# A change to a kernel

A Trainium2 kernel in raw Bass for eight cores. Each change is traced through the code before it is run; then its result is given, and at the end why.

## The inputs

From the reference program:

~~~python
kernel_name = 'mk_seq_preln_d1_jaxref_1024_8058e7'
def setup_inputs(seed: int = 0):
    np.random.seed(seed)
    _w = jnp.asarray
    def _L0_attn_setup():
        import jax, jax.numpy as jnp
        import numpy as np
        import math
        HIDDEN = 1024
        HEADS = 16
        HEAD_DIM = HIDDEN // HEADS
        NUM_FEATURES = 64
        B, N = (4, 4096)
        def _feature_map(x, rf):
            proj = jnp.einsum('bhnd,fd->bhnf', x, rf) / jnp.sqrt(jnp.float32(NUM_FEATURES))
            norm = jnp.linalg.norm(x, axis=-1, keepdims=True)
            return jnp.exp(proj - norm)
        key = jax.random.key(seed)
        ks = jax.random.split(key, 5)
        x = jax.random.normal(ks[0], (B, N, HIDDEN), dtype=jnp.float32)
        w_qkv = jax.random.normal(ks[1], (3 * HIDDEN, HIDDEN), dtype=jnp.float32) / math.sqrt(HIDDEN)
        w_out = jax.random.normal(ks[2], (HIDDEN, HIDDEN), dtype=jnp.float32) / math.sqrt(HIDDEN)
        b_out = jnp.zeros((HIDDEN,), dtype=jnp.float32)
        random_features = jax.random.normal(ks[3], (NUM_FEATURES, HEAD_DIM), dtype=jnp.float32)
        return {'x': x, 'w_qkv': w_qkv, 'w_out': w_out, 'b_out': b_out, 'random_features': random_features}
    _L0_attn_in = _L0_attn_setup()
    def _L0_ffn_setup():
        import jax, jax.numpy as jnp
        import numpy as np
        HIDDEN = 1024
        INTER = 4096
        key = jax.random.key(seed)
        k1, k2, k3, k4, k5 = jax.random.split(key, 5)
        hidden_states = jax.random.normal(k1, (4, 2048, HIDDEN), dtype=jnp.float32)
        W1 = jax.random.normal(k2, (HIDDEN, INTER), dtype=jnp.float32) * (1.0 / np.sqrt(HIDDEN))
        b1 = jax.random.normal(k3, (INTER,), dtype=jnp.float32) * 0.02
        W2 = jax.random.normal(k4, (INTER, HIDDEN), dtype=jnp.float32) * (1.0 / np.sqrt(INTER))
        b2 = jax.random.normal(k5, (HIDDEN,), dtype=jnp.float32) * 0.02
        return {'hidden_states': hidden_states, 'W1': W1, 'b1': b1, 'W2': W2, 'b2': b2}
    _L0_ffn_in = _L0_ffn_setup()
    _d = {
        "L0_attn_x": _L0_attn_in["x"],
        "L0_attn_w_qkv": _L0_attn_in["w_qkv"],
        "L0_attn_w_out": _L0_attn_in["w_out"],
        "L0_attn_b_out": _L0_attn_in["b_out"],
        "L0_attn_random_features": _L0_attn_in["random_features"],
        "L0_ffn_W1": _L0_ffn_in["W1"],
        "L0_ffn_b1": _L0_ffn_in["b1"],
        "L0_ffn_W2": _L0_ffn_in["W2"],
        "L0_ffn_b2": _L0_ffn_in["b2"],
    }
    _x0 = _d["L0_attn_x"]
    _d["L0_attn_x"] = jax.random.normal(jax.random.fold_in(jax.random.key(seed), 1), (8, 2048, 1024), dtype=_x0.dtype)
    del _x0
    return _d
~~~

## The kernel

This version passes the check below. Parts that the changes do not touch are left out, as marked.

~~~python
import math
import numpy as np
from contextlib import ExitStack
import concourse.bass as bass
import concourse.mybir as mybir
from concourse.bass_utils import run_bass_kernel_spmd
F32 = mybir.dt.float32
BF16 = mybir.dt.bfloat16
AF = mybir.ActivationFunctionType
OP = mybir.AluOpType
NCORES = 8
D = 1024
T = 2048
INTER = 4096
C1 = 512
NC1 = T // C1
TH = 1024
NTH = T // TH
NG = 8
GI = INTER // NG
PE_SEMS = ("pe_sum", "pe_ssq", "pe_k", "pe_v", "pe_nk", "pe_kp", "pe_kv", "pe_ks", "pe_q", "pe_nq",
           "pe_qp", "pe_den", "pe_ex", "pe_m", "pe_out", "pe_f1", "pe_f2", "pe_st",
           "pe_avg", "pe_avq")
ACT_SEMS = ("act_mean", "act_lnv", "act_rstd", "act_k", "act_v", "act_nk", "act_nk2", "act_kp",
            "act_q", "act_qt", "act_e1", "act_e2", "act_e3", "act_sc", "act_kvb", "act_rr",
            "act_xb", "act_l2m", "act_l2v", "act_l2r", "act_h", "act_hi",
            "act_msq", "act_l2s", "act_l2q", "act_rl")
DVE_SEMS = ("dve_init", "dve_zero", "dve_xsq", "dve_msq", "dve_var", "dve_sub", "dve_u", "dve_ksq",
            "dve_kpre", "dve_kvs", "dve_ssb", "dve_qsq", "dve_den", "dve_qn", "dve_m",
            "dve_x2", "dve_l2q", "dve_l2v", "dve_l2s", "dve_u2", "dve_acc", "dve_o", "dve_lo")
DMA_SEMS = ("d_bias", "d_x0a", "d_x0b", "d_wka", "d_wkb", "d_obk", "d_obq", "d_rf", "d_wva", "d_wvb", "d_x1", "d_x2",
            "d_x3", "d_expf", "d_wq", "d_wo", "d_xr0", "d_xr1", "d_xr2", "d_xr3", "d_w1a", "d_w1b",
            "d_w2a", "d_w2b", "d_o0", "d_o1", "d_o2")
def build_nc():
    nc = bass.Bass("TRN2", target_bir_lowering=False)
    xT = nc.dram_tensor("xT", [D, T], F32, kind="ExternalInput").ap()
    wqkvT = nc.dram_tensor("wqkvT", [D, 3 * D], F32, kind="ExternalInput").ap()
    woutT = nc.dram_tensor("woutT", [D, D], F32, kind="ExternalInput").ap()
    w1 = nc.dram_tensor("w1", [D, INTER], F32, kind="ExternalInput").ap()
    w2 = nc.dram_tensor("w2", [INTER, D], F32, kind="ExternalInput").ap()
    rf2 = nc.dram_tensor("rf2", [128, 128], F32, kind="ExternalInput").ap()
    obk = nc.dram_tensor("obk", [128, 128], F32, kind="ExternalInput").ap()
    expf_h = nc.dram_tensor("expf", [128, 1024], F32, kind="ExternalInput").ap()
    obq_h = nc.dram_tensor("obq", [128, 64], F32, kind="ExternalInput").ap()
    bout_h = nc.dram_tensor("bout", [128, 8], F32, kind="ExternalInput").ap()
    b1_h = nc.dram_tensor("b1", [128, 32], F32, kind="ExternalInput").ap()
    b2_h = nc.dram_tensor("b2", [128, 8], F32, kind="ExternalInput").ap()
    outT = nc.dram_tensor("outT", [D, T], F32, kind="ExternalOutput").ap()
    xT_r = xT.rearrange("(dc p) t -> p dc t", p=128)
    wqkvT_r = wqkvT.rearrange("(dc p) o -> p dc o", p=128)
    woutT_r = woutT.rearrange("(dc p) o -> p dc o", p=128)
    w1_r = w1.rearrange("(dc p) i -> p dc i", p=128)
    w2_r = w2.rearrange("(ic p) o -> p ic o", p=128)
    outT_r = outT.rearrange("(j p) t -> p j t", p=128)
    with ExitStack() as es:
        S = {n: es.enter_context(nc.semaphore(n))
             for n in PE_SEMS + ACT_SEMS + DVE_SEMS + DMA_SEMS}
        def sbuf(n, sh, dt, stack=es):
            return stack.enter_context(nc.sbuf_tensor(n, sh, dt))
        cst = sbuf("cst", [128, 8], F32)
        bout = sbuf("bout_sb", [128, 8], F32)
        b1s = sbuf("b1_sb", [128, 32], F32)
        b2s = sbuf("b2_sb", [128, 8], F32)
        rf2b = sbuf("rf2_bf", [128, 128], BF16)
        obkb = sbuf("obk_bf", [128, 128], BF16)
        ones = sbuf("ones_bf", [128, 128], BF16)
# ... lines 67 to 73 left out
        kvb = sbuf("KV_bf", [128, 1024], BF16)
        ssb = sbuf("s_sb", [128, 8], F32)
        scols = sbuf("s_cols", [128, 256], BF16)
        nrmk = sbuf("nrmk", [128, 64], F32)
        nrmk2 = sbuf("nrmk2", [128, 64], F32)
        Mt = [sbuf(f"Mt{i}", [128, C1], BF16) for i in range(2)]
        Rt = [sbuf(f"Rt{i}", [128, C1], BF16) for i in range(2)]
        Vt = sbuf("Vt", [128, C1], F32)
        msq = sbuf("msq", [128, C1], F32)
# ... lines 83 to 86 left out
        U = sbuf("u", [128, 8 * T], BF16)
        qt = sbuf("qt_sb", [128, 8 * T], BF16)
        wqb = sbuf("wq_bf", [128, 8 * D], BF16)
        h_sb = wqb
# ... lines 91 to 102 left out
        x2 = sbuf("x2_sb", [128, 8 * T], F32)
# ... lines 104 to 108 left out
        ostg = [sbuf(f"ostg{i}", [128, TH], F32) for i in range(3)]
        PA = es.enter_context(nc.psum_tensor("PA", [128, 1024], F32))
        PB = es.enter_context(nc.psum_tensor("PB", [128, 1024], F32))
        PC = es.enter_context(nc.psum_tensor("PC", [128, 1024], F32))
        PD = es.enter_context(nc.psum_tensor("PD", [128, 1024], F32))
        def half(ps, k):
            return ps[:, 512 * k:512 * k + 512]
        A0, A1 = half(PA, 0), half(PA, 1)
        B0, B1 = half(PB, 0), half(PB, 1)
        K0, K1 = half(PC, 0), half(PC, 1)
        D0, D1 = half(PD, 0), half(PD, 1)
        BIG = [A0, A1]
        PROJ = [K0, K1]
        EXP = [B0, B1]
        def out_bank(c, j):
            return [A0, A1][j % 2] if c == 0 else [A0, A1, K0, K1][j % 4]
        W1g = [qt[:, 0:4096], qt[:, 4096:8192]]
        W2g = [qt[:, 8192:12288], qt[:, 12288:16384]]
        def cols8(ap):
            return ap.rearrange("p (j t) -> p j t", j=8)
        def piece(buf, c, k, n=1):
            return buf[:, c * 4096 + k * C1:c * 4096 + (k + n) * C1]
        def blk(buf, k, n=1):
            return buf[:, k * C1:(k + n) * C1]
        def u_done(c):
            return 8 + 2 * c
        def value_part(c, k):
            return (k % 4, k // 4) if c == 0 else (k // 2, k % 2)
        N_TABLE = 15
        N_INIT = 23
        def pe_prog(t):
            def mm(out, lhsT, rhs, k, n):
                return t.matmul(out, lhsT, rhs, start=k == 0, stop=k == n - 1)
            def ln1_first():
                t.wait_ge(S["dve_init"], N_INIT)
                for dc in range(8):
                    if dc % 4 == 0:
                        t.wait_ge(S["d_x0a" if dc == 0 else "d_x0b"], 16)
                    i = mm(D0, ones[:], blk(xst[0], dc), dc, 8)
                i.then_inc(S["pe_sum"], 1)
                for dc in range(8):
                    if dc % 4 == 0:
                        t.wait_ge(S["dve_xsq"], 1 + dc // 4)
                    i = mm(D1, ones[:], piece(U, 0, dc), dc, 8)
                i.then_inc(S["pe_ssq"], 1)
            def sums(x, x2):
                for i, src in enumerate((x, x2)):
                    for k in range(8):
                        a, g = divmod(k, 4)
                        m = t.matmul(D0[32 * g:32 * g + 32, :], sel[i][:], src(k),
                                     start=i == 0 and a == 0, stop=i == 1 and a == 1)
                return m
            def averages(n):
                t.wait_ge(S["act_hi"], n)
                t.wait_ge(S["dve_lo"], n)
                for i, bank in enumerate((D0, D1)):
                    t.matmul(bank, avg[i][:], part[0][:], start=True, stop=False)
                    m = t.matmul(bank, avg[i][:], part[1][:], start=False, stop=True)
                    m.then_inc(S["pe_avg" if i == 0 else "pe_avq"], 1)
            def ln1_sums(c):
                t.wait_ge(S[f"d_x{c}"], 16)
                t.wait_ge(S["act_mean"], c)
                t.wait_ge(S["act_nk"], 1 if c < 3 else 2)
                t.wait_ge(S["dve_xsq"], 2 * c + 2)
                sums(lambda k: blk(xst[c % 2], k), lambda k: piece(U, c, k)).then_inc(S["pe_st"], 1)
            def ln1_averages(c):
                t.wait_ge(S["dve_var"], c)
                if c > 1:
                    t.wait_ge(S["dve_ssb"], c - 1)
                averages(c)
            def key_group(c, j):
                n = 8 * c + j
                if n == 0:
                    t.wait_ge(S["d_wka"], 16)
                elif n == 4:
                    t.wait_ge(S["d_wkb"], 16)
                if n >= 2:
                    t.wait_ge(S["act_k"], n - 1)
                for dc in range(8):
                    if j == 0:
                        if c == 0:
                            t.wait_ge(S["dve_u"], dc + 1)
                        elif dc % 4 == 0:
                            t.wait_ge(S["dve_u"], u_done(c) - 1 + dc // 4)
                    i = mm(BIG[j % 2], wkb[:, dc * D + j * 128:dc * D + (j + 1) * 128],
                           piece(U, c, dc), dc, 8)
                i.then_inc(S["pe_k"], 1)
            def value_group(c, k):
                n = 8 * c + k
                s4, r = value_part(c, k)
                if n == 0:
                    t.wait_ge(S["d_wva"], 16)
                elif n == 4:
                    t.wait_ge(S["d_wvb"], 16)
                if k >= 2:
                    t.wait_ge(S["act_v"], n - 1)
                elif c > 0:
                    t.wait_ge(S["dve_kvs"], c)
                for dc in range(8):
                    i = mm(EXP[k % 2],
                           U[:, c * 4096 + dc * C1 + s4 * 128:c * 4096 + dc * C1 + (s4 + 1) * 128],
                           wvb[:, dc * D + r * 512:dc * D + (r + 1) * 512], dc, 8)
                i.then_inc(S["pe_v"], 1)
            def key_norms(c):
                if c == 0:
                    t.wait_ge(S["d_obk"], 16)
                t.wait_ge(S["dve_ksq"], 8 * c + 8)
                t.wait_ge(S["act_mean"], min(c + 2, NC1) if c > 0 else 1)
                if c > 0:
                    t.wait_ge(S["act_nk"], c)
                for s4 in range(4):
                    for j in range(8):
                        i = mm(D0[:, s4 * 16:(s4 + 1) * 16],
                               sqb[:, j * C1 + s4 * 128:j * C1 + (s4 + 1) * 128],
                               obkb[:, 16 * j:16 * (j + 1)], j, 8)
                i.then_inc(S["pe_nk"], 1)
            def key_features(c, s4):
                n = 4 * c + s4
                if n == 0:
                    t.wait_ge(S["d_rf"], 16)
                else:
                    t.wait_ge(S["dve_kpre"], n)
                for p in range(8):
                    i = t.matmul(PC[:, p * 128:(p + 1) * 128],
                                 k_c[:, p * C1 + s4 * 128:p * C1 + (s4 + 1) * 128],
                                 rf2b[:], start=True, stop=True)
                i.then_inc(S["pe_kp"], 1)
# ... lines 236 to 346 left out
            def ln2_averages(i):
                if i == 0:
                    t.wait_ge(S["dve_den"], NC1)
                else:
                    t.wait_ge(S["dve_l2v"], i)
                averages(NC1 + i)
# ... lines 353 to 373 left out
            def ffn_down(gp, th):
# ... lines 375 to 378 left out
                for j in range(8):
# ... lines 380 to 383 left out
                    elif n == 1:
                        t.wait_ge(S["act_l2s"], NC1)
                        t.wait_ge(S["dve_l2v"], NC1)
                    elif n - 1 <= 48:
                        t.wait_ge(S["dve_acc"], n - 1)
                    else:
                        t.wait_ge(S["dve_o"], n - 1 - 48)
                    for icg in range(8):
                        if j == 0 and icg in (0, 7):
                            t.wait_ge(S["act_h"], b0 + (7 if icg == 0 else 8))
                        for r in range(2):
                            m = mm(half(ps, r),
# ... lines 396 to 400 left out
            for c in range(NC1):
# ... lines 402 to 410 left out
                for k in range(8):
                    value_group(c, k)
                    if k == 1:
                        key_norms(c)
                    if k % 2 == 1:
                        key_features(c, k // 2)
                    if c == 0 and k == 3:
                        ln1_sums(1)
                    if c == 0 and k == 5:
                        ln1_averages(1)
            for s in range(8):
                for j in range(8):
# ... lines 423 to 462 left out
        def act_prog(s):
            def sums_copy(n):
                s.wait_ge(S["pe_st"], n)
                s.copy(out=part[0][:], in_=D0).then_inc(S["act_hi"], 1)
            def mean(c):
                if c == 0:
                    s.wait_ge(S["pe_sum"], 1)
                    s.mul(Mt[0][:], D0, cst[:, 0:1]).then_inc(S["act_mean"], 1)
                else:
                    s.wait_ge(S["pe_avg"], c)
                    s.copy(out=Mt[c % 2][:], in_=D0).then_inc(S["act_mean"], 1)
            def rstd(c):
                s.wait_ge(S["dve_var"], c + 1)
                s.activation(out=msq[:], in_=Vt[:], func=AF.Ln,
                             bias=cst[:, 1:2]).then_inc(S["act_lnv"], 1)
                s.wait_ge(S["act_lnv"], c + 1)
                if c >= 2:
                    s.wait_ge(S["dve_u"], u_done(c - 2))
                s.activation(out=Rt[c % 2][:], in_=msq[:], func=AF.Exp,
                             scale=cst[:, 5:6]).then_inc(S["act_rstd"], 1)
            def key_copy(c, j):
                s.wait_ge(S["pe_k"], 8 * c + j + 1)
                if c > 0 and j == 0:
                    s.wait_ge(S["pe_kp"], 4 * c)
                    s.wait_ge(S["dve_ksq"], 8 * c)
                s.copy(out=blk(k_c, j), in_=BIG[j % 2]).then_inc(S["act_k"], 1)
            def value_copy(c, k):
                s4, r = value_part(c, k)
                s.wait_ge(S["pe_v"], 8 * c + k + 1)
                if c > 0 and k == 0:
                    s.wait_ge(S["pe_kv"], c)
                s.copy(out=v_c[:, s4 * D + r * 512:s4 * D + (r + 1) * 512],
                       in_=EXP[k % 2]).then_inc(S["act_v"], 1)
            def key_norms(c):
                s.wait_ge(S["pe_nk"], c + 1)
                s.activation(out=nrmk[:], in_=D0[:, 0:64], func=AF.Ln).then_inc(S["act_nk"], 1)
                s.wait_ge(S["act_nk"], c + 1)
                if c > 0:
                    s.wait_ge(S["dve_kpre"], 4 * c)
                s.activation(out=nrmk2[:], in_=nrmk[:], func=AF.Exp,
                             scale=cst[:, 4:5]).then_inc(S["act_nk2"], 1)
            def key_exp(c, s4):
                s.wait_ge(S["dve_kpre"], 4 * c + s4 + 1)
                if c > 0 and s4 == 0:
                    s.wait_ge(S["pe_ks"], c)
                s.activation(out=kp_c[:, s4 * D:(s4 + 1) * D], in_=kpre[s4 % 2][:],
                             func=AF.Exp).then_inc(S["act_kp"], 1)
            def query_copy(c, j):
                s.wait_ge(S["pe_q"], 8 * c + j + 1)
                if c > 0:
                    s.wait_ge(S["pe_qp"], 8 * (c - 1) + j + 1)
                    if j == 0:
                        s.wait_ge(S["dve_qsq"], 8 * c)
                s.copy(out=blk(q_c, j), in_=BIG[j % 2]).then_inc(S["act_q"], 1)
            def query_exp(c, p):
                s.wait_ge(S["pe_qp"], 8 * c + p + 1)
                s.activation(out=piece(qt, c, p), in_=PROJ[p % 2], func=AF.Exp,
                             scale=cst[:, 2:3]).then_inc(S["act_qt"], 1)
# ... lines 521 to 556 left out
            def ln2_square(i, j):
                s.wait_ge(S["dve_x2"], 8 * i + j + 1)
                s.activation(out=piece(U, i, j), in_=piece(x2, i, j),
                             func=AF.Square).then_inc(S["act_l2q"], 1)
            def ln2_mean(i):
                s.wait_ge(S["pe_avg"], NC1 + i)
                if i >= 2:
                    s.wait_ge(S["dve_l2s"], 2 * (i - 2) + 2)
                s.copy(out=Mt[i % 2][:], in_=D0).then_inc(S["act_l2m"], 1)
                s.activation(out=msq[:], in_=D0, func=AF.Square).then_inc(S["act_l2s"], 1)
            def ln2_rstd(i):
# ... lines 568 to 573 left out
                s.activation(out=Rt[i % 2][:], in_=msq[:], func=AF.Exp,
                             scale=cst[:, 5:6]).then_inc(S["act_l2r"], 1)
            s.wait_ge(S["dve_init"], N_INIT)
            mean(0)
            rstd(0)
            for c in range(NC1):
                for j in range(8):
                    key_copy(c, j)
# ... lines 582 to 589 left out
                key_norms(c)
                value_copy(c, 2)
                key_exp(c, 0)
                value_copy(c, 3)
                if c == 0:
                    sums_copy(1)
                value_copy(c, 4)
                key_exp(c, 1)
                value_copy(c, 5)
                if c == 0:
                    mean(1)
                    rstd(1)
                value_copy(c, 6)
                key_exp(c, 2)
                value_copy(c, 7)
                key_exp(c, 3)
# ... lines 606 to 661 left out
        def dve_prog(v):
            def init(ap, val):
                v.memset(ap, val).then_inc(S["dve_init"], 1)
            def x_square(c):
                v.wait_ge(S[f"d_x{c}"], 16)
                for h in range(2):
                    a = blk(xst[c % 2], 4 * h, 4)
                    v.tensor_mul(piece(U, c, 4 * h, 4), a, a).then_inc(S["dve_xsq"], 1)
            def sums_rest(n):
                v.wait_ge(S["pe_st"], n)
                v.wait_ge(S["act_hi"], n)
                v.tensor_sub(part[1][:], D0, part[0][:]).then_inc(S["dve_lo"], 1)
            def mean_square(c):
                v.wait_ge(S["act_mean"], c + 1)
                if c > 0:
                    v.wait_ge(S["act_rstd"], c)
                v.tensor_mul(msq[:], Mt[c % 2][:], Mt[c % 2][:]).then_inc(S["dve_msq"], 1)
            def variance(c):
                v.wait_ge(S["dve_msq"], c + 1)
                if c == 0:
                    v.wait_ge(S["pe_ssq"], 1)
                    v.scalar_tensor_tensor(out=Vt[:], in0=D1, scalar=cst[:, 0:1], in1=msq[:],
                                           op0=OP.mult, op1=OP.subtract).then_inc(S["dve_var"], 1)
                else:
                    v.wait_ge(S["pe_avq"], c)
                    v.tensor_sub(Vt[:], D1, msq[:]).then_inc(S["dve_var"], 1)
            def center(c):
                for h in range(2):
                    a = cols8(blk(xst[c % 2], 0, 8))[:, 4 * h:4 * h + 4]
                    v.tensor_sub(a, a, Mt[c % 2][:, None, :].broadcast_to(
                        [128, 4, C1])).then_inc(S["dve_sub"], 1)
# ... lines 693 to 700 left out
            def key_square(c, j):
                v.wait_ge(S["act_k"], 8 * c + j + 1)
                if c > 0 and j == 0:
                    v.wait_ge(S["pe_nk"], c)
                v.tensor_mul(blk(sqb, j), blk(k_c, j), blk(k_c, j)).then_inc(S["dve_ksq"], 1)
            def key_exponent(c, s4):
                v.wait_ge(S["pe_kp"], 4 * c + s4 + 1)
                v.wait_ge(S["act_nk2"], c + 1)
                if 4 * c + s4 >= 2:
                    v.wait_ge(S["act_kp"], 4 * c + s4 - 1)
                v.scalar_tensor_tensor(
                    out=kpre[s4 % 2].ap().rearrange("p (a b f) -> p a b f", a=8, b=2),
                    in0=PC.ap().rearrange("p (a b f) -> p a b f", a=8, b=2),
                    scalar=cst[:, 2:3],
                    in1=nrmk2[:, s4 * 16:(s4 + 1) * 16].rearrange(
                        "p (a b) -> p a b", a=8)[:, :, :, None].broadcast_to([128, 8, 2, 64]),
                    op0=OP.mult, op1=OP.subtract).then_inc(S["dve_kpre"], 1)
# ... lines 718 to 738 left out
            def fold_copy(p):
                v.wait_ge(S["pe_m"], p + 1)
                v.tensor_copy(out=Mb[:, p * D:(p + 1) * D], in_=PB[:]).then_inc(S["dve_m"], 1)
            def denom(c):
                v.wait_ge(S["pe_den"], c + 1)
                v.wait_ge(S["act_e3"], c + 1)
                if c > 0:
                    v.wait_ge(S["act_rr"], c)
                v.tensor_add(rD[:], D1, rE[c % 2][:]).then_inc(S["dve_den"], 1)
            def normalise(c, p):
                v.wait_ge(S["pe_ex"], 8 * c + p + 1)
                v.tensor_mul(piece(qt, c, p), EXP[p % 2], piece(qt, c, p)).then_inc(S["dve_qn"], 1)
            def residual(c, j):
                v.wait_ge(S["pe_out"], 8 * c + j + 1)
                if j == 0:
                    v.wait_ge(S[f"d_xr{c}"], 16)
                v.scalar_tensor_tensor(out=piece(x2, c, j), in0=out_bank(c, j),
                                       scalar=bout[:, j:j + 1], in1=piece(x2, c, j),
                                       op0=OP.add, op1=OP.add).then_inc(S["dve_x2"], 1)
            def ln2_square(h):
                v.wait_ge(S["act_xb"], 4 * h + 4)
                a = blk(xb2[0], 4 * h, 4)
                v.tensor_mul(piece(U, 0, 4 * h, 4), a, a).then_inc(S["dve_l2q"], 1)
            def ln2_variance(i):
                v.wait_ge(S["pe_avq"], NC1 + i)
                v.wait_ge(S["act_l2s"], i + 1)
                if i > 0:
                    v.wait_ge(S["act_l2r"], i)
                v.tensor_sub(Vt[:], D1, msq[:]).then_inc(S["dve_l2v"], 1)
            def ln2_center(i, h):
                a = cols8(blk(xb2[i % 2], 0, 8))[:, 4 * h:4 * h + 4]
                v.wait_ge(S["act_l2m"], i + 1)
                v.tensor_sub(a, a, Mt[i % 2][:, None, :].broadcast_to(
                    [128, 4, C1])).then_inc(S["dve_l2s"], 1)
# ... lines 773 to 788 left out
            init(avg[1][:], 1.0 / 16384.0)
            v.wait_ge(S["dve_init"], N_TABLE)
            for g in range(4):
                init(avg[0][32 * g:32 * g + 16, :], 1.0 / 16384.0)
                init(avg[1][32 * g:32 * g + 16, :], 0.0)
            for h in range(2):
                v.wait_ge(S["d_x0a" if h == 0 else "d_x0b"], 16)
                a = blk(xst[0], 4 * h, 4)
                v.tensor_mul(piece(U, 0, 4 * h, 4), a, a).then_inc(S["dve_xsq"], 1)
            v.wait_ge(S["dve_init"], N_INIT)
            mean_square(0)
            variance(0)
            v.wait_ge(S["dve_xsq"], 2)
            for dc in range(8):
                v.tensor_sub(blk(xst[0], dc), blk(xst[0], dc), Mt[0][:]).then_inc(S["dve_sub"], 1)
            v.wait_ge(S["act_rstd"], 1)
            for dc in range(8):
                v.wait_ge(S["dve_sub"], dc + 1)
                v.tensor_mul(piece(U, 0, dc), blk(xst[0], dc), Rt[0][:]).then_inc(S["dve_u"], 1)
            v.memset(kvb[:], 0.0).then_inc(S["dve_zero"], 1)
            v.memset(scols[:], 0.0).then_inc(S["dve_zero"], 1)
            for j in range(8):
                key_square(0, j)
            key_exponent(0, 0)
            x_square(1)
            key_exponent(0, 1)
            sums_rest(1)
            mean_square(1)
# ... lines 817 to 889 left out
            for gp in range(NG // 2):
                for th in range(NTH):
                    for j in range(8):
                        n = 16 * gp + 8 * th + j
                        ps = (PC if j % 2 == 0 else PD).ap().rearrange("p (c t) -> p c t", c=2)
                        xs = x2v[:, 2 * th:2 * th + 2, j, :]
                        v.wait_ge(S["pe_f2"], n + 1)
                        if gp == 0 and j == 0:
                            v.wait_ge(S["dve_x2"], 16 * th + 16)
                            v.wait_ge(S["act_xb"], 16 * th + 16)
                        elif gp > 0:
                            v.wait_ge(S["dve_acc"], n - 15)
                        if gp < NG // 2 - 1:
                            v.tensor_add(xs, xs, ps).then_inc(S["dve_acc"], 1)
                        else:
# ... lines 905 to 907 left out
                            v.scalar_tensor_tensor(
                                out=ostg[k % 3].ap().rearrange("p (c t) -> p c t", c=2), in0=ps,
                                scalar=b2s[:, j:j + 1], in1=xs,
                                op0=OP.add, op1=OP.add).then_inc(S["dve_o"], 1)
        def pool_prog(g):
            def load(out, in_, sem):
                g.dma_start(out=out, in_=in_).then_inc(S[sem], 16)
            x0v = cols8(xst[0].ap())
            load(x0v[:, 0:4], xT_r[:, 0:4, 0:C1], "d_x0a")
            load(x0v[:, 4:8], xT_r[:, 4:8, 0:C1], "d_x0b")
            load(cols8(wkb.ap())[:, :, 0:512], wqkvT_r[:, :, 1024:1536], "d_wka")
            load(cols8(wkb.ap())[:, :, 512:1024], wqkvT_r[:, :, 1536:2048], "d_wkb")
            load(obkb[:], obk, "d_obk")
            load(obqb[:], obq_h, "d_obq")
            load(rf2b[:], rf2, "d_rf")
            load(cols8(wvb.ap())[:, :, 0:512], wqkvT_r[:, :, 2048:2560], "d_wva")
            load(cols8(wvb.ap())[:, :, 512:1024], wqkvT_r[:, :, 2560:3072], "d_wvb")
            load(cols8(xst[1].ap()), xT_r[:, :, C1:2 * C1], "d_x1")
            load(expfb[:], expf_h, "d_expf")
            g.wait_ge(S["dve_u"], u_done(0))
            g.wait_ge(S["pe_sum"], 1)
            load(cols8(xst[0].ap()), xT_r[:, :, 2 * C1:3 * C1], "d_x2")
            load(cols8(wqb.ap()), wqkvT_r[:, :, 0:1024], "d_wq")
            g.wait_ge(S["dve_u"], u_done(1))
            g.wait_ge(S["pe_st"], 1)
            load(cols8(xst[1].ap()), xT_r[:, :, 3 * C1:4 * C1], "d_x3")
            g.wait_ge(S["pe_k"], 32)
            load(cols8(wob.ap()), woutT_r[:, :, :], "d_wo")
            def load_w1(k):
                load(W1g[k % 2].rearrange("p (dc i) -> p dc i", dc=8),
                     w1_r[:, :, k * GI:(k + 1) * GI], "d_w1a" if k % 2 == 0 else "d_w1b")
            def load_w2(k):
                load(W2g[k % 2].rearrange("p (ic o) -> p ic o", ic=4),
                     w2_r[:, 4 * k:4 * k + 4, :], "d_w2a" if k % 2 == 0 else "d_w2b")
            for c in range(4):
                g.wait_ge(S["pe_out"], 8 * c + 8)
                if c < 2:
                    load_w1(c)
                else:
                    load_w2(c - 2)
            for gp in range(NG // 2 - 1):
                for gg in range(2):
                    g.wait_ge(S["pe_f1"], 16 * gp + 12 + 4 * gg)
                    load_w1(2 * gp + 2 + gg)
                g.wait_ge(S["pe_f2"], 16 * gp + 16)
                load_w2(2 * gp + 2)
                load_w2(2 * gp + 3)
        def sp_prog(q):
            q.dma_start(out=bout[:], in_=bout_h).then_inc(S["d_bias"], 16)
            q.dma_start(out=b1s[:], in_=b1_h).then_inc(S["d_bias"], 16)
            q.dma_start(out=b2s[:], in_=b2_h).then_inc(S["d_bias"], 16)
            def load_residual(c):
                q.dma_start(out=cols8(piece(x2, c, 0, 8)),
                            in_=xT_r[:, :, c * C1:(c + 1) * C1]).then_inc(S[f"d_xr{c}"], 16)
            q.wait_ge(S["dve_u"], u_done(3))
            q.wait_ge(S["pe_st"], NC1 - 1)
            load_residual(0)
            q.wait_ge(S["pe_v"], 32)
            load_residual(2)
            q.wait_ge(S["pe_kp"], 16)
            q.wait_ge(S["act_kp"], 16)
            q.wait_ge(S["dve_ksq"], 32)
            load_residual(3)
            q.wait_ge(S["pe_m"], 8)
            load_residual(1)
            for th in range(NTH):
                for j in range(8):
                    k = 8 * th + j
                    q.wait_ge(S["dve_o"], k + 1)
                    if k >= 3:
                        q.wait_ge(S[f"d_o{k % 3}"], 16 * (k // 3))
                    q.dma_start(out=outT_r[:, j, th * TH:(th + 1) * TH],
                                in_=ostg[k % 3][:]).then_inc(S[f"d_o{k % 3}"], 16)
            for b, n in ((0, 6), (1, 5), (2, 5)):
                q.wait_ge(S[f"d_o{b}"], 16 * n)
        with nc.Block() as block:
            block.tensor(pe_prog)
# ... lines 985 to 989 left out
def kernel(L0_attn_x, L0_attn_w_qkv, L0_attn_w_out, L0_attn_b_out,
           L0_attn_random_features, L0_ffn_W1, L0_ffn_b1, L0_ffn_W2, L0_ffn_b2):
    x = np.asarray(L0_attn_x, dtype=np.float32)
    wqkvT = np.ascontiguousarray(np.asarray(L0_attn_w_qkv, np.float32).T)
    woutT = np.ascontiguousarray(np.asarray(L0_attn_w_out, np.float32).T)
    w1 = np.ascontiguousarray(np.asarray(L0_ffn_W1, np.float32))
    w2 = np.ascontiguousarray(np.asarray(L0_ffn_W2, np.float32))
    rf = np.asarray(L0_attn_random_features, np.float32)
    b_out = np.asarray(L0_attn_b_out, np.float32)
    b1 = np.asarray(L0_ffn_b1, np.float32)
    b2 = np.asarray(L0_ffn_b2, np.float32)
    rf2 = np.zeros((128, 128), np.float32)
    rf2[0:64, 0:64] = rf.T
    rf2[64:128, 64:128] = rf.T
    obk = np.zeros((128, 128), np.float32)
# ... lines 1005 to 1007 left out
    expf = np.zeros((128, 1024), np.float32)
# ... lines 1009 to 1012 left out
    obq = np.zeros((2, 64, 2, 8, 2, 2), np.float32)
# ... lines 1014 to 1016 left out
    obq = np.ascontiguousarray(obq.reshape(128, 64))
    bout_h = np.ascontiguousarray(b_out.reshape(8, 128).T)
    b1_h = np.ascontiguousarray(b1.reshape(32, 128).T)
    b2_h = np.ascontiguousarray(b2.reshape(8, 128).T)
    nc = build_nc()
    in_maps = []
    for c in range(NCORES):
        in_maps.append({
            "xT": np.ascontiguousarray(x[c].T),
            "wqkvT": wqkvT, "woutT": woutT, "w1": w1, "w2": w2,
            "rf2": rf2, "obk": obk, "obq": obq, "expf": expf,
            "bout": bout_h, "b1": b1_h, "b2": b2_h,
        })
    res = run_bass_kernel_spmd(nc, in_maps, core_ids=list(range(NCORES)))
    out = np.stack([np.ascontiguousarray(r["outT"].T) for r in res.results], axis=0)
    return out
~~~

## The check

Each version is built for the chip and then run in the instruction-level simulator with its race detector on. The run must end, and the outputs must be finite and agree with the reference within bounds. A version can fail by a data race, a semaphore race, a deadlock, NaN or inf, wrong values, a read of memory that it has not written, or a refusal by the build. The simulator fills memory that was never written with NaN and refuses most reads of bytes that still belong to an earlier tile.

## Change 1, to the kernel above

~~~diff
--- before.py
+++ after.py
@@ -19,25 +19,27 @@
 NG = 8
 GI = INTER // NG
 PE_SEMS = ("pe_sum", "pe_ssq", "pe_k", "pe_v", "pe_nk", "pe_kp", "pe_kv", "pe_ks", "pe_q", "pe_nq",
-           "pe_qp", "pe_den", "pe_ex", "pe_m", "pe_out", "pe_f1", "pe_f2", "pe_st",
+           "pe_qp", "pe_den", "pe_ex", "pe_m", "pe_out", "pe_f1", "pe_f2", "pe_last", "pe_st",
            "pe_avg", "pe_avq")
-ACT_SEMS = ("act_mean", "act_lnv", "act_rstd", "act_k", "act_v", "act_nk", "act_nk2", "act_kp",
+ACT_SEMS = ("act_mean", "act_m0", "act_lnv", "act_rstd", "act_k", "act_v", "act_nk", "act_nk2", "act_kp",
             "act_q", "act_qt", "act_e1", "act_e2", "act_e3", "act_sc", "act_kvb", "act_rr",
             "act_xb", "act_l2m", "act_l2v", "act_l2r", "act_h", "act_hi",
             "act_msq", "act_l2s", "act_l2q", "act_rl")
 DVE_SEMS = ("dve_init", "dve_zero", "dve_xsq", "dve_msq", "dve_var", "dve_sub", "dve_u", "dve_ksq",
             "dve_kpre", "dve_kvs", "dve_ssb", "dve_qsq", "dve_den", "dve_qn", "dve_m",
             "dve_x2", "dve_l2q", "dve_l2v", "dve_l2s", "dve_u2", "dve_acc", "dve_o", "dve_lo")
-DMA_SEMS = ("d_bias", "d_x0a", "d_x0b", "d_wka", "d_wkb", "d_obk", "d_obq", "d_rf", "d_wva", "d_wvb", "d_x1", "d_x2",
+DMA_SEMS = ("d_bias", "d_x0a", "d_x0b", "d_x0c", "d_x0d", "d_wka", "d_wkb", "d_wkc", "d_wkd", "d_obk", "d_obq", "d_rf", "d_wva", "d_wvb", "d_x1", "d_x2",
             "d_x3", "d_expf", "d_wq", "d_wo", "d_xr0", "d_xr1", "d_xr2", "d_xr3", "d_w1a", "d_w1b",
             "d_w2a", "d_w2b", "d_o0", "d_o1", "d_o2")
 def build_nc():
     nc = bass.Bass("TRN2", target_bir_lowering=False)
-    xT = nc.dram_tensor("xT", [D, T], F32, kind="ExternalInput").ap()
-    wqkvT = nc.dram_tensor("wqkvT", [D, 3 * D], F32, kind="ExternalInput").ap()
-    woutT = nc.dram_tensor("woutT", [D, D], F32, kind="ExternalInput").ap()
-    w1 = nc.dram_tensor("w1", [D, INTER], F32, kind="ExternalInput").ap()
-    w2 = nc.dram_tensor("w2", [INTER, D], F32, kind="ExternalInput").ap()
+    xs = nc.dram_tensor("xs", [NC1 * 128, 8 * C1], F32, kind="ExternalInput").ap()
+    wk = nc.dram_tensor("wk", [4 * 128, 2048], F32, kind="ExternalInput").ap()
+    wv = nc.dram_tensor("wv", [2 * 128, 4096], F32, kind="ExternalInput").ap()
+    wq = nc.dram_tensor("wq", [128, 8192], F32, kind="ExternalInput").ap()
+    wout = nc.dram_tensor("wout", [128, 8192], F32, kind="ExternalInput").ap()
+    w1 = nc.dram_tensor("w1", [NG * 128, 4096], F32, kind="ExternalInput").ap()
+    w2 = nc.dram_tensor("w2", [NG * 128, 4096], F32, kind="ExternalInput").ap()
     rf2 = nc.dram_tensor("rf2", [128, 128], F32, kind="ExternalInput").ap()
     obk = nc.dram_tensor("obk", [128, 128], F32, kind="ExternalInput").ap()
     expf_h = nc.dram_tensor("expf", [128, 1024], F32, kind="ExternalInput").ap()
@@ -46,11 +48,8 @@
     b1_h = nc.dram_tensor("b1", [128, 32], F32, kind="ExternalInput").ap()
     b2_h = nc.dram_tensor("b2", [128, 8], F32, kind="ExternalInput").ap()
     outT = nc.dram_tensor("outT", [D, T], F32, kind="ExternalOutput").ap()
-    xT_r = xT.rearrange("(dc p) t -> p dc t", p=128)
-    wqkvT_r = wqkvT.rearrange("(dc p) o -> p dc o", p=128)
-    woutT_r = woutT.rearrange("(dc p) o -> p dc o", p=128)
-    w1_r = w1.rearrange("(dc p) i -> p dc i", p=128)
-    w2_r = w2.rearrange("(ic p) o -> p ic o", p=128)
+    def rows(ap, k):
+        return ap[128 * k:128 * k + 128, :]
     outT_r = outT.rearrange("(j p) t -> p j t", p=128)
     with ExitStack() as es:
         S = {n: es.enter_context(nc.semaphore(n))
@@ -74,6 +73,7 @@
         kvb = sbuf("KV_bf", [128, 1024], BF16)
         ssb = sbuf("s_sb", [128, 8], F32)
         scols = sbuf("s_cols", [128, 256], BF16)
+        first = sbuf("first", [128, 1], F32)
         nrmk = sbuf("nrmk", [128, 64], F32)
         nrmk2 = sbuf("nrmk2", [128, 64], F32)
         Mt = [sbuf(f"Mt{i}", [128, C1], BF16) for i in range(2)]
@@ -132,25 +132,33 @@
             return buf[:, k * C1:(k + n) * C1]
         def u_done(c):
             return 8 + 2 * c
+        LAST = ((0, 512), (512, 768), (768, 1024))
         def value_part(c, k):
             return (k % 4, k // 4) if c == 0 else (k // 2, k % 2)
         N_TABLE = 15
-        N_INIT = 23
+        N_INIT = 24
         def pe_prog(t):
             def mm(out, lhsT, rhs, k, n):
                 return t.matmul(out, lhsT, rhs, start=k == 0, stop=k == n - 1)
+            def warm(n):
+                for _ in range(n):
+                    t.matmul(B0, ones[:], piece(U, 3, 0), start=True, stop=True)
             def ln1_first():
                 t.wait_ge(S["dve_init"], N_INIT)
-                for dc in range(8):
-                    if dc % 4 == 0:
-                        t.wait_ge(S["d_x0a" if dc == 0 else "d_x0b"], 16)
-                    i = mm(D0, ones[:], blk(xst[0], dc), dc, 8)
-                i.then_inc(S["pe_sum"], 1)
-                for dc in range(8):
-                    if dc % 4 == 0:
-                        t.wait_ge(S["dve_xsq"], 1 + dc // 4)
-                    i = mm(D1, ones[:], piece(U, 0, dc), dc, 8)
+                warm(14)
+                for q in range(5):
+                    if q < 4:
+                        t.wait_ge(S["d_x0" + "abcd"[q]], 16)
+                        for dc in (2 * q, 2 * q + 1):
+                            i = mm(D0, ones[:], blk(xst[0], dc), dc, 8)
+                        if q == 3:
+                            i.then_inc(S["pe_sum"], 1)
+                    if q > 0:
+                        t.wait_ge(S["dve_xsq"], q)
+                        for dc in (2 * q - 2, 2 * q - 1):
+                            i = mm(D1, ones[:], piece(U, 0, dc), dc, 8)
                 i.then_inc(S["pe_ssq"], 1)
+                warm(14)
             def sums(x, x2):
                 for i, src in enumerate((x, x2)):
                     for k in range(8):
@@ -169,7 +177,7 @@
                 t.wait_ge(S[f"d_x{c}"], 16)
                 t.wait_ge(S["act_mean"], c)
                 t.wait_ge(S["act_nk"], 1 if c < 3 else 2)
-                t.wait_ge(S["dve_xsq"], 2 * c + 2)
+                t.wait_ge(S["dve_xsq"], 2 * c + 4)
                 sums(lambda k: blk(xst[c % 2], k), lambda k: piece(U, c, k)).then_inc(S["pe_st"], 1)
             def ln1_averages(c):
                 t.wait_ge(S["dve_var"], c)
@@ -178,10 +186,8 @@
                 averages(c)
             def key_group(c, j):
                 n = 8 * c + j
-                if n == 0:
-                    t.wait_ge(S["d_wka"], 16)
-                elif n == 4:
-                    t.wait_ge(S["d_wkb"], 16)
+                if c == 0 and j % 2 == 0:
+                    t.wait_ge(S["d_wk" + "abcd"[j // 2]], 16)
                 if n >= 2:
                     t.wait_ge(S["act_k"], n - 1)
                 for dc in range(8):
@@ -190,7 +196,8 @@
                             t.wait_ge(S["dve_u"], dc + 1)
                         elif dc % 4 == 0:
                             t.wait_ge(S["dve_u"], u_done(c) - 1 + dc // 4)
-                    i = mm(BIG[j % 2], wkb[:, dc * D + j * 128:dc * D + (j + 1) * 128],
+                    i = mm(BIG[j % 2], wkb[:, j // 2 * 2048 + dc * 256 + j % 2 * 128:
+                                               j // 2 * 2048 + dc * 256 + j % 2 * 128 + 128],
                            piece(U, c, dc), dc, 8)
                 i.then_inc(S["pe_k"], 1)
             def value_group(c, k):
@@ -207,7 +214,7 @@
                 for dc in range(8):
                     i = mm(EXP[k % 2],
                            U[:, c * 4096 + dc * C1 + s4 * 128:c * 4096 + dc * C1 + (s4 + 1) * 128],
-                           wvb[:, dc * D + r * 512:dc * D + (r + 1) * 512], dc, 8)
+                           wvb[:, r * 4096 + dc * 512:r * 4096 + (dc + 1) * 512], dc, 8)
                 i.then_inc(S["pe_v"], 1)
             def key_norms(c):
                 if c == 0:
@@ -388,6 +395,14 @@
                         t.wait_ge(S["dve_acc"], n - 1)
                     else:
                         t.wait_ge(S["dve_o"], n - 1 - 48)
+                    if n == 63:
+                        for k, (c0, c1) in enumerate(LAST):
+                            for icg in range(8):
+                                m = mm(ps[:, c0:c1], W2g[icg // 4][:, (icg % 4) * 1024 + j * 128:
+                                                                   (icg % 4) * 1024 + (j + 1) * 128],
+                                       h_sb[:, icg * 1024 + c0:icg * 1024 + c1], icg, 8)
+                            m.then_inc(S["pe_last"], 1)
+                        continue
                     for icg in range(8):
                         if j == 0 and icg in (0, 7):
                             t.wait_ge(S["act_h"], b0 + (7 if icg == 0 else 8))
@@ -414,9 +429,9 @@
                         key_norms(c)
                     if k % 2 == 1:
                         key_features(c, k // 2)
-                    if c == 0 and k == 3:
+                    if c == 0 and k == 2:
                         ln1_sums(1)
-                    if c == 0 and k == 5:
+                    if c == 0 and k == 4:
                         ln1_averages(1)
             for s in range(8):
                 for j in range(8):
@@ -574,7 +589,10 @@
                 s.activation(out=Rt[i % 2][:], in_=msq[:], func=AF.Exp,
                              scale=cst[:, 5:6]).then_inc(S["act_l2r"], 1)
             s.wait_ge(S["dve_init"], N_INIT)
+            s.activation(out=first[:], in_=cst[:, 0:1], func=AF.Ln)
             mean(0)
+            s.activation(out=msq[:], in_=D0, func=AF.Square,
+                         scale=cst[:, 0:1]).then_inc(S["act_m0"], 1)
             rstd(0)
             for c in range(NC1):
                 for j in range(8):
@@ -590,15 +608,16 @@
                 key_norms(c)
                 value_copy(c, 2)
                 key_exp(c, 0)
-                value_copy(c, 3)
                 if c == 0:
                     sums_copy(1)
+                value_copy(c, 3)
                 value_copy(c, 4)
-                key_exp(c, 1)
-                value_copy(c, 5)
                 if c == 0:
                     mean(1)
+                key_exp(c, 1)
+                if c == 0:
                     rstd(1)
+                value_copy(c, 5)
                 value_copy(c, 6)
                 key_exp(c, 2)
                 value_copy(c, 7)
@@ -673,12 +692,13 @@
                 v.tensor_sub(part[1][:], D0, part[0][:]).then_inc(S["dve_lo"], 1)
             def mean_square(c):
                 v.wait_ge(S["act_mean"], c + 1)
-                if c > 0:
-                    v.wait_ge(S["act_rstd"], c)
+                v.wait_ge(S["act_rstd"], c)
                 v.tensor_mul(msq[:], Mt[c % 2][:], Mt[c % 2][:]).then_inc(S["dve_msq"], 1)
             def variance(c):
-                v.wait_ge(S["dve_msq"], c + 1)
+                if c > 0:
+                    v.wait_ge(S["dve_msq"], c)
                 if c == 0:
+                    v.wait_ge(S["act_m0"], 1)
                     v.wait_ge(S["pe_ssq"], 1)
                     v.scalar_tensor_tensor(out=Vt[:], in0=D1, scalar=cst[:, 0:1], in1=msq[:],
                                            op0=OP.mult, op1=OP.subtract).then_inc(S["dve_var"], 1)
@@ -791,26 +811,31 @@
             for g in range(4):
                 init(avg[0][32 * g:32 * g + 16, :], 1.0 / 16384.0)
                 init(avg[1][32 * g:32 * g + 16, :], 0.0)
-            for h in range(2):
-                v.wait_ge(S["d_x0a" if h == 0 else "d_x0b"], 16)
-                a = blk(xst[0], 4 * h, 4)
-                v.tensor_mul(piece(U, 0, 4 * h, 4), a, a).then_inc(S["dve_xsq"], 1)
-            v.wait_ge(S["dve_init"], N_INIT)
-            mean_square(0)
+            init(piece(U, 3, 0), 0.0)
+            for q in range(4):
+                v.wait_ge(S["d_x0" + "abcd"[q]], 16)
+                a = blk(xst[0], 2 * q, 2)
+                v.tensor_mul(piece(U, 0, 2 * q, 2), a, a).then_inc(S["dve_xsq"], 1)
+            def first_center(dc):
+                v.tensor_sub(blk(xst[0], dc), blk(xst[0], dc), Mt[0][:]).then_inc(S["dve_sub"], 1)
+            v.wait_ge(S["act_mean"], 1)
+            first_center(0)
+            first_center(1)
             variance(0)
-            v.wait_ge(S["dve_xsq"], 2)
-            for dc in range(8):
-                v.tensor_sub(blk(xst[0], dc), blk(xst[0], dc), Mt[0][:]).then_inc(S["dve_sub"], 1)
+            for dc in range(2, 6):
+                first_center(dc)
             v.wait_ge(S["act_rstd"], 1)
             for dc in range(8):
                 v.wait_ge(S["dve_sub"], dc + 1)
                 v.tensor_mul(piece(U, 0, dc), blk(xst[0], dc), Rt[0][:]).then_inc(S["dve_u"], 1)
+                if dc < 2:
+                    first_center(6 + dc)
             v.memset(kvb[:], 0.0).then_inc(S["dve_zero"], 1)
             v.memset(scols[:], 0.0).then_inc(S["dve_zero"], 1)
             for j in range(8):
                 key_square(0, j)
+            x_square(1)
             key_exponent(0, 0)
-            x_square(1)
             key_exponent(0, 1)
             sums_rest(1)
             mean_square(1)
@@ -893,6 +918,17 @@
                         n = 16 * gp + 8 * th + j
                         ps = (PC if j % 2 == 0 else PD).ap().rearrange("p (c t) -> p c t", c=2)
                         xs = x2v[:, 2 * th:2 * th + 2, j, :]
+                        if n == 63:
+                            for k, (c0, c1) in enumerate(LAST):
+                                v.wait_ge(S["pe_last"], k + 1)
+                                if k == 0:
+                                    v.wait_ge(S["dve_acc"], n - 15)
+                                    v.wait_ge(S["d_o0"], 80)
+                                v.scalar_tensor_tensor(
+                                    out=ostg[0][:, c0:c1], in0=PD[:, c0:c1], scalar=b2s[:, j:j + 1],
+                                    in1=x2v[:, 2 + c0 // 512, j, c0 % 512:c0 % 512 + c1 - c0],
+                                    op0=OP.add, op1=OP.add).then_inc(S["dve_o"], 1)
+                            continue
                         v.wait_ge(S["pe_f2"], n + 1)
                         if gp == 0 and j == 0:
                             v.wait_ge(S["dve_x2"], 16 * th + 16)
@@ -912,33 +948,31 @@
         def pool_prog(g):
             def load(out, in_, sem):
                 g.dma_start(out=out, in_=in_).then_inc(S[sem], 16)
-            x0v = cols8(xst[0].ap())
-            load(x0v[:, 0:4], xT_r[:, 0:4, 0:C1], "d_x0a")
-            load(x0v[:, 4:8], xT_r[:, 4:8, 0:C1], "d_x0b")
-            load(cols8(wkb.ap())[:, :, 0:512], wqkvT_r[:, :, 1024:1536], "d_wka")
-            load(cols8(wkb.ap())[:, :, 512:1024], wqkvT_r[:, :, 1536:2048], "d_wkb")
+            for q in range(4):
+                load(blk(xst[0], 2 * q, 2), rows(xs, 0)[:, 1024 * q:1024 * q + 1024],
+                     "d_x0" + "abcd"[q])
+            for q in range(4):
+                load(wkb[:, 2048 * q:2048 * q + 2048], rows(wk, q), "d_wk" + "abcd"[q])
             load(obkb[:], obk, "d_obk")
+            load(rf2b[:], rf2, "d_rf")
+            load(wvb[:, 0:4096], rows(wv, 0), "d_wva")
+            load(xst[1][:], rows(xs, 1), "d_x1")
+            load(wvb[:, 4096:8192], rows(wv, 1), "d_wvb")
             load(obqb[:], obq_h, "d_obq")
-            load(rf2b[:], rf2, "d_rf")
-            load(cols8(wvb.ap())[:, :, 0:512], wqkvT_r[:, :, 2048:2560], "d_wva")
-            load(cols8(wvb.ap())[:, :, 512:1024], wqkvT_r[:, :, 2560:3072], "d_wvb")
-            load(cols8(xst[1].ap()), xT_r[:, :, C1:2 * C1], "d_x1")
             load(expfb[:], expf_h, "d_expf")
             g.wait_ge(S["dve_u"], u_done(0))
             g.wait_ge(S["pe_sum"], 1)
-            load(cols8(xst[0].ap()), xT_r[:, :, 2 * C1:3 * C1], "d_x2")
-            load(cols8(wqb.ap()), wqkvT_r[:, :, 0:1024], "d_wq")
+            load(xst[0][:], rows(xs, 2), "d_x2")
+            load(wqb[:], wq, "d_wq")
             g.wait_ge(S["dve_u"], u_done(1))
             g.wait_ge(S["pe_st"], 1)
-            load(cols8(xst[1].ap()), xT_r[:, :, 3 * C1:4 * C1], "d_x3")
+            load(xst[1][:], rows(xs, 3), "d_x3")
             g.wait_ge(S["pe_k"], 32)
-            load(cols8(wob.ap()), woutT_r[:, :, :], "d_wo")
+            load(wob[:], wout, "d_wo")
             def load_w1(k):
-                load(W1g[k % 2].rearrange("p (dc i) -> p dc i", dc=8),
-                     w1_r[:, :, k * GI:(k + 1) * GI], "d_w1a" if k % 2 == 0 else "d_w1b")
+                load(W1g[k % 2], rows(w1, k), "d_w1a" if k % 2 == 0 else "d_w1b")
             def load_w2(k):
-                load(W2g[k % 2].rearrange("p (ic o) -> p ic o", ic=4),
-                     w2_r[:, 4 * k:4 * k + 4, :], "d_w2a" if k % 2 == 0 else "d_w2b")
+                load(W2g[k % 2], rows(w2, k), "d_w2a" if k % 2 == 0 else "d_w2b")
             for c in range(4):
                 g.wait_ge(S["pe_out"], 8 * c + 8)
                 if c < 2:
@@ -953,12 +987,12 @@
                 load_w2(2 * gp + 2)
                 load_w2(2 * gp + 3)
         def sp_prog(q):
+            q.wait_ge(S["d_x0d"], 16)
             q.dma_start(out=bout[:], in_=bout_h).then_inc(S["d_bias"], 16)
             q.dma_start(out=b1s[:], in_=b1_h).then_inc(S["d_bias"], 16)
             q.dma_start(out=b2s[:], in_=b2_h).then_inc(S["d_bias"], 16)
             def load_residual(c):
-                q.dma_start(out=cols8(piece(x2, c, 0, 8)),
-                            in_=xT_r[:, :, c * C1:(c + 1) * C1]).then_inc(S[f"d_xr{c}"], 16)
+                q.dma_start(out=piece(x2, c, 0, 8), in_=rows(xs, c)).then_inc(S[f"d_xr{c}"], 16)
             q.wait_ge(S["dve_u"], u_done(3))
             q.wait_ge(S["pe_st"], NC1 - 1)
             load_residual(0)
@@ -970,15 +1004,18 @@
             load_residual(3)
             q.wait_ge(S["pe_m"], 8)
             load_residual(1)
-            for th in range(NTH):
-                for j in range(8):
-                    k = 8 * th + j
-                    q.wait_ge(S["dve_o"], k + 1)
-                    if k >= 3:
-                        q.wait_ge(S[f"d_o{k % 3}"], 16 * (k // 3))
-                    q.dma_start(out=outT_r[:, j, th * TH:(th + 1) * TH],
-                                in_=ostg[k % 3][:]).then_inc(S[f"d_o{k % 3}"], 16)
-            for b, n in ((0, 6), (1, 5), (2, 5)):
+            for k in range(15):
+                th, j = divmod(k, 8)
+                q.wait_ge(S["dve_o"], k + 1)
+                if k >= 3:
+                    q.wait_ge(S[f"d_o{k % 3}"], 16 * (k // 3))
+                q.dma_start(out=outT_r[:, j, th * TH:(th + 1) * TH],
+                            in_=ostg[k % 3][:]).then_inc(S[f"d_o{k % 3}"], 16)
+            for k, (c0, c1) in enumerate(LAST):
+                q.wait_ge(S["dve_o"], 16 + k)
+                q.dma_start(out=outT_r[:, 7, TH + c0:TH + c1],
+                            in_=ostg[0][:, c0:c1]).then_inc(S["d_o0"], 16)
+            for b, n in ((0, 8), (1, 5), (2, 5)):
                 q.wait_ge(S[f"d_o{b}"], 16 * n)
         with nc.Block() as block:
             block.tensor(pe_prog)
@@ -1019,14 +1056,19 @@
     b1_h = np.ascontiguousarray(b1.reshape(32, 128).T)
     b2_h = np.ascontiguousarray(b2.reshape(8, 128).T)
     nc = build_nc()
+    wq, wk, wv = (wqkvT[:, i * D:(i + 1) * D] for i in range(3))
+    def tiled(w, cols):
+        return np.ascontiguousarray(w.reshape(w.shape[0] // 128, 128, -1, cols).transpose(
+            2, 1, 0, 3)).reshape(-1, w.shape[0] // 128 * cols)
+    shared = {
+        "wk": tiled(wk, 256), "wv": tiled(wv, 512), "wq": tiled(wq, D), "wout": tiled(woutT, D),
+        "w1": tiled(w1, GI),
+        "w2": np.ascontiguousarray(w2.reshape(NG, 4, 128, D).transpose(0, 2, 1, 3)).reshape(-1, 4 * D),
+        "rf2": rf2, "obk": obk, "obq": obq, "expf": expf, "bout": bout_h, "b1": b1_h, "b2": b2_h,
+    }
     in_maps = []
     for c in range(NCORES):
-        in_maps.append({
-            "xT": np.ascontiguousarray(x[c].T),
-            "wqkvT": wqkvT, "woutT": woutT, "w1": w1, "w2": w2,
-            "rf2": rf2, "obk": obk, "obq": obq, "expf": expf,
-            "bout": bout_h, "b1": b1_h, "b2": b2_h,
-        })
+        in_maps.append({"xs": tiled(np.ascontiguousarray(x[c].T), C1), **shared})
     res = run_bass_kernel_spmd(nc, in_maps, core_ids=list(range(NCORES)))
     out = np.stack([np.ascontiguousarray(r["outT"].T) for r in res.results], axis=0)
     return out
~~~

### Trace

1. The diff in order.
 - Semaphores added: `pe_last`, `act_m0`, `d_x0c/d`, `d_wkc/d`.
 - Inputs retiled on the host; `rows` slices them. New SBUF `first` [128,1].
 - `N_INIT` 24. `warm` writes B0 from `piece(U,3,0)`. `ln1_first` interleaves D0 and D1 in quarters.
 - `ln1_sums` waits `dve_xsq >= 2c+4`; `wkb` and `wvb` indices change.
 - PE splits the last down group (n=63) into three column ranges; `ln1_sums(1)`/`ln1_averages(1)` move earlier.
 - ACT: `first`, a Square into msq, and reordered copies.
 - DVE: quartered squares, `first_center`, `x_square(1)` before `key_exponent(0,0)`, last-output split.
 - Pool and SP loads and final stores; host tiling.

2. Init count. `init(piece(U, 3, 0), 0.0)` adds one increment, 23 to 24, matching `N_INIT = 24`. It covers U columns 12288..12799, which `warm` reads. PE waits `dve_init >= 24` first. `x_square(3)` rewrites that piece much later, behind `d_x3`, which follows `pe_st >= 1`; the PE issues that after the warm matmuls, and matmuls complete in order. Closed.

3. Warm writes B0 with start and stop. Next B0 user is `value_group(0,0)` on the same engine, starting afresh. No reader in between.

4. `ln1_first`. q=0: D0 blocks 0,1; q=1: blocks 2,3, then D1 pieces 0,1 after `dve_xsq >= 1`; q=4: D1 pieces 6,7 after `dve_xsq >= 4`. D0 and D1 are separate 2 KiB banks, so start flags do not clear each other. `pe_sum` falls on D0's block 7. ACT then reads D0 while PE writes D1: different banks. `piece` at q=4 follows `dve_xsq >= 4`. Closed.

5. Is xst[0] overwritten while PE or DVE still reads it? `first_center(0)` waits `act_mean >= 1`, which follows `pe_sum`, hence all D0 matmuls. The DVE squares also read xst[0]: the old code had `v.wait_ge(S["dve_xsq"], 2)` before centring; the new one has none explicitly. `first_center(0)` writes blk 0, read by the square of q=0, on the same engine. It is write after read on an in-order engine with three squares between it. The blocks of q=3 are 6 and 7; `first_center(6)` comes after `variance(0)`, whose `pe_ssq >= 1` implies `dve_xsq >= 4`. Blocks 0,1 are written before `variance(0)`, but `pe_sum` does not imply `dve_xsq >= 1` by itself: yet at q=1 PE waits `dve_xsq >= 1` before going on to q=2, and at q=2 and q=3 likewise: before the q=3 D0 matmuls PE has passed `dve_xsq >= 2`. So `pe_sum` implies squares 0 and 1 (blocks 0..3) done. Blocks 0,1 closed.

6. U in `tensor_mul(piece(U,0,dc), ...)`: it overwrites squares that PE reads for D1. `act_rstd >= 1` follows `dve_var`, which follows `pe_ssq`. Closed. `dve_sub` counting: before the loop centres 0..5 are six increments; dc=0 waits 1, then issues centre 6; dc=1 issues centre 7; dc=6 waits 7, dc=7 waits 8. Total 8, as before. Centre reading Mt[0] follows `act_mean`.

7. msq. ACT Square writes `(D0/1024)^2` into msq. Scale is the pointer `cst[:, 0:1]`, the column `mean(0)` uses as its multiplier, so the value is the mean squared, unrounded by bf16. `variance(0)` waits `act_m0 >= 1`. Then `rstd(0)` writes msq after `dve_var >= 1`. Legal: ACT reads PSUM and writes SBUF. `first` takes Ln of `cst[:,0:1]`, positive, after init; nothing reads it.

8. `dve_msq` counts: `mean_square(0)` is gone, so `mean_square(1)` brings 1; `variance(1)` waits `dve_msq >= 1`, c=3 waits 3. Consistent. `mean_square(1)` waits `act_rstd >= 1`, satisfied after `rstd(0)` read msq. No printed wait elsewhere names `dve_msq`.

9. `dve_xsq` totals: 4 for chunk 0, then 2 each. `ln1_sums(1)` waits 2·1+4 = 6, right; c=3 waits 10. No other printed user.

10. `ln1_sums(1)` now after value k=2 and before `key_features(0,1)`. It waits `d_x1`, `act_mean >= 1`, `act_nk >= 1`, `dve_xsq >= 6`. Could it deadlock? DVE reaches `x_square(1)` after `key_square(0,7)`, before `key_exponent(0,0)`; it waits only `d_x1`. `d_x1` is issued by Pool without waits. PE `key_features(0,0)` precedes at k=1. ACT: `key_norms(0)` then `value_copy(0,2)`, `key_exp(0,0)`, `sums_copy(1)`. PE order: value 2, sums, value 3 (waits `act_v >= 2`), `key_features(0,1)` (waits `dve_kpre >= 1`), value 4 (waits `act_v >= 3`), averages, value 5. `key_exp(0,0)` needs `dve_kpre >= 1`, from `key_exponent(0,0)`, which needs `pe_kp >= 1` and `act_nk2`. Runs.

11. `averages(1)` after value 4: waits `dve_var >= 1`, `act_hi >= 1`, `dve_lo >= 1`. DVE: `key_exponent(0,1)` needs `pe_kp >= 2`, issued by PE after value 3 and before averages. Value 3 needs `act_v >= 2`, earlier copies. Then `sums_rest(1)` gives `dve_lo`, with `act_hi` from `sums_copy(1)`, which precedes `value_copy(0,3)`. ACT then `value_copy` 3, 4, then `mean(1)` needs `pe_avg >= 1`: PE averages follow value 4, which needs `act_v >= 3` (value_copy 2). Value 5 needs `act_v >= 4`. ACT `mean(1)`, `key_exp(0,1)` needs `dve_kpre >= 2`, produced before `sums_rest`. `rstd(1)` needs `dve_var >= 2`, from `variance(1)` after `mean_square(1)`. The DVE line after `mean_square(1)` is left out; in the unchanged order it came after value_copy 5 on ACT. If `key_exponent(0,2)` preceded `variance(1)` it would need `pe_kp >= 3`, issued after value 5, which needs only `act_v >= 4`: ACT has reached that already. `key_exponent(0,2)` also needs `act_kp >= 1`, done. `key_exponent(0,3)` would need value 7, which needs `act_v >= 6`, behind `rstd(1)`; formerly `rstd(1)` came after value_copy 5, so `act_v` was 6 there. Whether DVE has `key_exponent(0,3)` before `variance(1)` is not printed; that order would also have needed `act_kp >= 2`, which now too precedes `rstd(1)`. The naming suggests `variance(1)` is directly next, but it is unseen.

12. PSUM D0: `sums` writes D0 after `act_nk >= 1`, so ACT's norm read is over. `averages` overwrites D0 after `act_hi` and `dve_lo`. D1 is rewritten after `dve_var >= 1`. `mean(0)` and the Square both read D0; next D0 writer is `key_norms(0)`, which of ACT's semaphores waits `act_mean >= 1` only, while the Square reads D0 later. `dve_ksq >= 8` needs keys, hence `dve_u`, `act_rstd`, `dve_var`, `act_m0`. Ordered.

13. Weights. wk quarter q at 2048q, dc·256+col: the index `j//2*2048 + dc*256 + j%2*128` matches `tiled(wk,256)`, [4,128,8,256]. wv gives [2,128,8,512], matching `r*4096+dc*512`. `value_group(0,4)` has r=1, waiting `d_wvb`. w1 tiles [8,128,8,512]; w2 reshape (8,4,128,1024) transposed gives p, ic, o. xs gives [4,128,8,512]. The Python names `wq, wk, wv` on the host do not collide; in `dve_prog`, `xs` is local to that function, and `pool_prog` and `sp_prog` read the outer one. `first_center` is a closure in `dve_prog`. fp32 to bf16 casts remain on gpsimd; SP moves fp32 to fp32 x2.

14. Last group. n=63 is j=7, so PD; PE's usual `dve_o` wait 63-1-48 = 14 precedes, so DVE has finished n=61, the previous PD. But PE then writes PD[:,512:768] and next PD[:,768:1024] in bank D1, while DVE reads PD[:,512:768] after `pe_last >= 2`. Does anything keep the matmuls of k=2 behind that DVE read? The k=2 loop has no wait; its eight matmuls follow k=1's directly. DVE's wait is released as k=1's last matmul completes, so its read of columns 512..767 runs while PE writes 768..1023 of the same 2 KiB bank and the same quadrants. The Trainium skill's PSUM page calls a TensorE write and a VectorE read of one bank × quadrant a collision even at disjoint columns. However, DVE first handles k=0, 512 elements of fp32 from PSUM, roughly 0.6 µs after `pe_last` 1, while PE needs about 16 short matmuls of 256 columns for k=1 and k=2, also near 1.7 µs. Either way no semaphore orders them.
 Also k=2's start flag clears written bits for D1, but k=1 is complete, and its data stay.

15. Output side: `d_o0 >= 80` means stores 0,3,6,9,12 done before ostg[0] is reused; final stores wait `dve_o` 16,17,18; total `d_o0` 8·16. Fine. SP's store k=12 precedes. The `ffn_up` waits at n=63 are unaffected, `pe_f2` 64 having no printed waiter (Pool's last is 48).

16. Weighing: layouts, counts and the early reorder hold in the printed lines. The fault is bank D1 at n=63: DVE reads columns 512..767 while PE may write 768..1023, unordered. The check counts a bank conflict as a race, so the forecast is a data race; the residual doubt is whether the detector judges by bank or by bytes.

Verdict before the run: it fails with a data race (chance of passing: 36 in 100).

### Result

The version failed with a data race.

~~~text
PsumBankConflict: PSUM bank conflict (core 0): DVE READ(PD) and the earlier PE WRITE(PD) both use PSUM bank 7, partitions 0-31, and nothing orders them: the earlier instruction is PE instruction #3920 and engine DVE is only synchronized with PE instructions through #3912.
Prior Instruction I-4508 :  PE Matmult out=[dt.float32@PD_set+768:[[1024, 128], [1, 256]]] in=[dt.bfloat16@wq_bf_set+7936:[[8192, 128], [1, 256]], dt.bfloat16@qt_sb_set+16256:[[16384, 128], [1, 128]]] start_tensor_calc=False stop_tensor_calc=True tile_size=(128, 128) tile_position=(0, 0)  update:S[pe_last]++1
Current Instruction I-6010 : DVE TensorScalarPtr out=[dt.float32@ostg0_set+512:[[1024, 128], [1, 256]]] in=[dt.float32@PD_set+512:[[1024, 128], [1, 256]], dt.float32@b2_sb_set+7:[[8, 128], [1, 1]], dt.float32@x2_sb_set+15872:[[16384, 128], [1, 256]]] op0=AluOpType.add reverse0=False op1=AluOpType.add reverse1=False apply_transpose=False is_tensor_scalar_addr=False is_scalar_tensor_tensor=True is_tensor_tensor_scan=False negate_second_output=False  update:S[dve_o]++1
~~~

## Trying a fix

Step 14 found it: PE #3920 ends k=2 on PD+768, DVE reads PD+512, both bank 7; `pe_last` 2 covers PE only through #3912, eight matmuls earlier. k=2 needs another bank. PC serves once `dve_o` 15 shows n=62 read, and keeps the overlap that a `dve_o` 17 wait would remove.

~~~diff
--- before.py
+++ after.py
@@ -398,6 +398,8 @@
                     if n == 63:
                         for k, (c0, c1) in enumerate(LAST):
+                            if k == 2:
+                                t.wait_ge(S["dve_o"], 15)
                             for icg in range(8):
-                                m = mm(ps[:, c0:c1], W2g[icg // 4][:, (icg % 4) * 1024 + j * 128:
+                                m = mm(PC[:, 0:256] if k == 2 else ps[:, c0:c1], W2g[icg // 4][:, (icg % 4) * 1024 + j * 128:
                                                                    (icg % 4) * 1024 + (j + 1) * 128],
                                        h_sb[:, icg * 1024 + c0:icg * 1024 + c1], icg, 8)
@@ -926,5 +928,5 @@
                                     v.wait_ge(S["d_o0"], 80)
                                 v.scalar_tensor_tensor(
-                                    out=ostg[0][:, c0:c1], in0=PD[:, c0:c1], scalar=b2s[:, j:j + 1],
+                                    out=ostg[0][:, c0:c1], in0=PC[:, 0:256] if k == 2 else PD[:, c0:c1], scalar=b2s[:, j:j + 1],
                                     in1=x2v[:, 2 + c0 // 512, j, c0 % 512:c0 % 512 + c1 - c0],
                                     op0=OP.add, op1=OP.add).then_inc(S["dve_o"], 1)
~~~

The three ranges now lie in D0, D1 and K0, so each DVE read and any later PE write use different banks. `dve_o` 15 is n=62's release of PC and does not depend on n=63, so it cannot deadlock; later increments follow it on DVE. Totals and shapes stay: both PC slices have 256 columns. The remaining risk is a fault hidden in the final stores or in the numerical comparison, though the printed counts there agree. Chance of passing: 92 in 100.

The patched version passed the check.

The run confirms that no bank is shared by a PE write and a DVE read left unordered in n=63, and that results stay within bounds; the patched version was not run on a chip. The patch cures the fault. All three ranges stay, but the third now waits for DVE's read of n=62. That this wait cannot deadlock rested partly on left-out DVE lines; the run bears it out.

## Why change 1 failed

The rule goes by bank and partitions, not by columns: the Trainium skill's PSUM page says so of a TensorE write against a VectorE read in one bank and quadrant. Before the change, DVE read the last group only after `pe_f2` counted the whole of it. On a chip the page gives a collision error and mostly wrong read data if the two accesses coincide; whether they do there depends on timing, not run.

The trace in hindsight. The trace's forecast was right, and step 14 decided it. Step 14 is also right in "so DVE has finished n=61, the previous PD": `dve_o` counts from n=48, so 14 means n=48 to 61 are done. Its time estimates were guesses and not needed. Step 9's "No other printed user" leaves out `ln1_first`, whose `dve_xsq` waits step 4 had already checked. The result settles step 16's doubt: the detector judges by bank. Step 11 rested partly on left-out DVE lines after `mean_square(1)`; the patched version keeps that order and passed, so the check found no fault there. No second fault showed.

To carry over. When a PSUM result is split into column ranges so that a reader can start early, map each range to its 2 KiB bank, and check that no later range is written to a bank that another engine may still be reading on the same 32-partition quadrant, unless a semaphore wait orders the two.
